# Gated mixture of SwiGLU experts with shared expert and residual

A Trainium2 kernel in Tile, and a series of changes to it. Each change is traced through the code, then its result is given.

The kernel adds to `x` a gated sum of expert MLPs and one shared MLP, each a silu of the gate product times the up product, followed by the down product. It regroups the matmuls into hubs, batches and chains that combine blocks of weights and activations, so that fewer products are needed. The `items` loop calls `begin`, `pre`, `R2` and the `d_stage` generators. These record each operation in a `Plan` with its read and write views, and `Plan.order` chooses the order in which the operations are issued to PE, DVE, ACT, POOL and SP. Weights sit in `raw` and `rawd`, activations and most features in tagged SBUF rings, and partial products in the PSUM pools `ps_g` and `ps_o`. The framework adds the semaphores and gives each tile its slot at its first write.

## The inputs

The reference program's inputs, by name, type and shape:

~~~text
x: float32 [8, 512, 256]
fside_Bx8_0: float32 [8, 8]
condB_sharedgateprob: float32 [8]
L0_cond_Wg: float32 [8, 256, 1024]
L0_cond_Wu: float32 [8, 256, 1024]
L0_cond_Wd: float32 [8, 1024, 256]
L0_cond_Sg: float32 [256, 1024]
L0_cond_Su: float32 [256, 1024]
L0_cond_Sd: float32 [1024, 256]
~~~

## The kernel

This version passes the check below. Parts that the changes do not touch are left out, as marked.

~~~python
import bisect
import re
from contextlib import ExitStack
from functools import partial
import numpy as np
import concourse.bass as bass
import concourse.tile as tile
from concourse import mybir
from concourse.bass import ts
from concourse.masks import make_identity
from concourse._compat import with_exitstack
F32 = mybir.dt.float32
AF = mybir.ActivationFunctionType
ALU = mybir.AluOpType
PSUM = bass.MemoryType.PSUM
class Buf:
    def __init__(self, plan, pool, shape, dtype, name, tag=None, bufs=None, psum=False):
        self.plan, self.pool, self.args = plan, pool, (shape, dtype)
        self.kw = {"name": name, **({"tag": tag} if tag else {}), **({"bufs": bufs} if bufs else {})}
        self.psum, self.name = psum, name
        self.ring = None
        if tag is not None and bufs:
            self.ring = plan.rings.setdefault((id(pool), tag), Ring(bufs))
        self.last, self.readers, self.ops = {}, {}, []
        self.number = None
        self.tile = None
        n = 1
        for k in shape[1:]:
            n *= k
        if psum:
            at = np.zeros(n, np.int32)
        else:
            at = np.arange(n, dtype=np.int32) // 128
        parts = 1 if psum else 4
        at = at[None] + np.arange(parts, dtype=np.int32)[:, None] * (n // 128 + 1)
        self.shadow = at.reshape([parts, *shape[1:]])
    def real(self):
        if self.tile is None:
            self.tile = self.pool.tile(*self.args, **self.kw)
        return self.tile
class Ring:
    def __init__(self, bufs):
        self.bufs, self.tiles = bufs, []
        self.next, self.free = 0, [0.0] * bufs
class View:
    def __init__(self, buf, shadow, steps):
        self.buf, self.shadow, self.steps = buf, shadow, steps
        self._cells = None
    @property
    def shape(self):
        return (128, *self.shadow.shape[1:])
    def __getitem__(self, at):
        at = at if isinstance(at, tuple) else (at,)
        at = tuple(slice(x.start, x.start + x.size) if isinstance(x, bass.DynSlice) else x for x in at)
        first = at[0]
        parts = self.buf.shadow.shape[0]
        if first != slice(None):
            first = slice(0, 1) if parts == 1 else slice(first.start // 32, -(-first.stop // 32))
        return View(self.buf, self.shadow[(first, *at[1:])], [*self.steps, ("__getitem__", (at,), {})])
    def _later(self, what, a, kw):
        v = View(self.buf, self.shadow, [*self.steps, (what, a, kw)])
        v._cells = self.cells()
        return v
    def rearrange(self, *a, **kw):
        v = self._later("rearrange", a, kw)
        left, right = (re.findall(r"\([^)]*\)|\w+", side) for side in a[0].split("->"))
        names, sizes = [], []
        for item, n in zip(left, self.shape):
            parts = item.strip("()").split()
            known = [kw.get(p) for p in parts]
            rest = n
            for x in known:
                rest //= x or 1
            names += parts
            sizes += [rest if x is None else x for x in known]
        sizes[0] = self.shadow.shape[0]
        shadow = self.shadow.reshape(sizes)
        if not any("(" in item for item in right):
            v.shadow = shadow.transpose([names.index(n) for n in right])
            v._cells = None
        return v
    def unsqueeze(self, *a):
        return self._later("unsqueeze", a, {})
    def to_broadcast(self, *a):
        return self._later("to_broadcast", a, {})
    def size(self):
        n = 1
        for k in self.shadow.shape[1:]:
            n *= k
        return n
    def run(self):
        n = 1
        for k, step in zip(self.shadow.shape[:0:-1], self.shadow.strides[:0:-1]):
            if step != 4 * n:
                break
            n *= k
        return 4 * n
    def cells(self):
        if self._cells is None:
            self._cells = np.unique(self.shadow).tolist()
        return self._cells
    def real(self):
        t = self.buf.real()
        for what, a, kw in self.steps:
            t = getattr(t, what)(*a, **kw)
        return t
class Op:
    __slots__ = (
        "n", "engine", "took", "hold", "call", "before", "after", "tiles", "bufs", "lock", "left",
        "ready", "slack", "start", "end", "work", "soon",
    )
class Plan:
    AFTER = {"DVE": 35.0, "ACT": 35.0, "POOL": 80.0, "PE": 55.0, "SP": 30.0}
    def __init__(self):
        self.ops, self.rings = [], {}
    def pool(self, pool, psum=False, bufs=1):
        return PlannedPool(self, pool, psum, bufs)
    def add(self, engine, took, hold, call, writes, reads, lock=False, work=None):
        op = Op()
        op.n, op.engine, op.took, op.hold, op.call = len(self.ops), engine, took, hold, call
        op.before, op.after, op.tiles, op.bufs, op.lock, op.work = set(), [], [], set(), lock, work
        for v, write in [(v, True) for v in writes] + [(v, False) for v in reads]:
            buf = v.buf
            op.bufs.add(buf)
            if buf.number is None and buf.ring is not None:
                ring = buf.ring
                buf.number = len(ring.tiles)
                ring.tiles.append(buf)
            write |= buf.psum
            for c in v.cells():
                last = buf.last.get(c)
                if last is not None:
                    op.before.add(last)
                if write:
                    op.before.update(buf.readers.get(c, ()))
        for v in reads:
            for c in v.cells():
                v.buf.readers.setdefault(c, []).append(op)
        for v in (*writes, *(v for v in reads if v.buf.psum)):
            for c in v.cells():
                v.buf.last[c] = op
                v.buf.readers[c] = []
        op.before.discard(op)
        for buf in op.bufs:
            buf.ops.append(op)
        for b in op.before:
            b.after.append(op)
        op.tiles = [buf for buf in op.bufs if buf.ring is not None]
        self.ops.append(op)
        return op
    def slacks(self):
        t = 0.0
        for op in self.ops:
            if op.engine == "PE":
                op.slack = t
                t += op.hold
            else:
                op.slack = None
        end = t + 20000.0
        later = {}
        for ring in self.rings.values():
            for k in range(ring.bufs, len(ring.tiles)):
                first = ring.tiles[k].ops[0]
                for op in ring.tiles[k - ring.bufs].ops:
                    if op is not first:
                        later.setdefault(op.n, []).append(first)
        for op in reversed(self.ops):
            s = end if op.slack is None else op.slack
            for nxt in op.after + later.get(op.n, []):
                if nxt.n > op.n:
                    s = min(s, nxt.slack - op.took - self.AFTER[nxt.engine])
            op.slack = s
    def order(self):
        self.slacks()
        engines = ("PE", "DVE", "ACT", "POOL", "SP")
        free = dict.fromkeys(engines, 0.0)
        waiting = {e: [] for e in engines}
        accessed = {}
        for op in self.ops:
            op.left = len(op.before)
            op.ready = 0.0
            if not op.left:
                waiting[op.engine].append(op)
        for ring in self.rings.values():
            for buf in ring.tiles:
                accessed[buf] = len(buf.ops)
        lock_free, lock_by = 0.0, None
        rings = {True: 0.0, False: 0.0}
        heavy = []
        done = []
        while len(done) < len(self.ops):
            best = None
            for e in engines:
                found = None
                could = []
                for op in waiting[e]:
# ... lines 197 to 200 left out
                    t = max([t, *(buf.ring.free[0] for buf in new)])
                    wait = op.lock and lock_by != e and lock_free > t
                    could.append((lock_free if wait else t, wait, op))
                if could:
                    first = min(c[0] for c in could)
# ... lines 206 to 222 left out
            if op.work is not None:
# ... lines 224 to 230 left out
                else:
                    left, at = op.work[0], begin
                    for a, b in heavy:
                        if b <= at or left <= 0:
                            continue
                        if at < a:
                            d = min(left, a - at)
                            left, at = left - d, at + d
                        if left > 0:
                            d = min(left, (b - at) * op.work[2])
                            left, at = left - d, at + d / op.work[2]
                    fin = at + left
                    op.end = fin + (1250.0 if op.hold < 400.0 else 1900.0)
                rings[own] = fin
            else:
                op.end = t + op.took
            if op.lock:
                lock_free, lock_by = t + op.hold, e
            done.append(op)
            for buf in op.bufs:
                if buf in accessed:
                    accessed[buf] -= 1
                    if not accessed[buf]:
                        bisect.insort(buf.ring.free, max(o.end for o in buf.ops) + 40.0)
            for nxt in op.after:
                nxt.left -= 1
                if nxt.engine == e and op.work is None:
# ... lines 258 to 261 left out
                if not nxt.left:
                    waiting[nxt.engine].append(nxt)
        return done
class PlannedPool:
    def __init__(self, plan, pool, psum, bufs):
        self.plan, self.pool, self.psum, self.bufs = plan, pool, psum, bufs
    def tile(self, shape, dtype, name, tag=None, bufs=None):
        n = bufs or self.bufs
        buf = Buf(self.plan, self.pool, list(shape), dtype, name, tag, n if tag else None, self.psum)
        return View(buf, buf.shadow, [])
class Engine:
    PSUM = {"DVE": (160.0, 1.03, 83.0), "ACT": (164.0, 0.836, 94.0)}
    SBUF = {"DVE": (141.0, 1.043, 83.0), "ACT": (191.0, 0.848, 94.0), "POOL": (186.0, 2.12, 44.0)}
    def __init__(self, plan, name, real):
        self._plan, self._name, self._real = plan, name, real
    def __getattr__(self, what):
        def called(*a, **kw):
            views = [x for x in (*a, *kw.values()) if isinstance(x, View)]
            out = a[0]
            writes = [out] if isinstance(out, View) else []
            reads = [v for v in views if v is not out]
            def call():
                r = [x.real() if isinstance(x, View) else x for x in a]
                k = {n: x.real() if isinstance(x, View) else x for n, x in kw.items()}
                return getattr(self._real, what)(*r, **k)
            return self._note(what, call, out, writes, reads, kw)
        return called
    def _note(self, what, call, out, writes, reads, kw):
        e = self._name
        if what == "dma_start":
# ... lines 292 to 328 left out
):
# ... lines 330 to 337 left out
    B, S, D = x.shape
    E, _, F = Wg.shape
    P = 128
    HF = S // 2
    NT = S // P
    NE = E + 1
    NI = 4
    NR = 5
    NH = B // NI
    CI = (0.0, 1.0, -1.0, 2.0)
    SPS = {"01": (1, 0), "02": (0, 2), "12": (1, 2), "03": (3, 0), "13": (3, 1), "23": (3, 2)}
    def cof(r, s):
        return CI[r] + 0.5 * s
    def pick(t, a, b=None):
        if b is None:
            return t[:, a : a + 1]
        step = b - a
        stop = b + (1 if step > 0 else -1)
        return t[:, a : (None if stop < 0 else stop) : step]
    def pool(name, bufs=1, **kw):
        made = ctx.enter_context(tc.tile_pool(name=name, bufs=bufs, **kw))
        return PlannedPool(plan, made, kw.get("space") == PSUM, bufs)
    const = pool("const")
    xpool = pool("x", 4)
    fpool = pool("f", 2)
    hpool = pool("h", 6)
    apool = pool("ap", 1)
    spool = pool("s", 3)
    dpool = pool("d", 2)
    xxpool = pool("xx", 2)
    vpool = pool("V", 2)
    dram = pool("dram", 1, space=bass.MemoryType.DRAM)
    ps_g = pool("ps_g", 3, space=PSUM)
    ps_o = pool("ps_o", 1, space=PSUM)
    raw = const.tile([P, 2 * NR, 2, 2, P], F32, name="raw")
    rawd = const.tile([P, NI, 2, 2, P], F32, name="rawd")
    Pt = const.tile([P, 2, 8, HF], F32, name="Pt")
    Dt = const.tile([P, 2, 8, HF], F32, name="Dt")
    NCH = 9
    sums = const.tile([P, NCH, 4, HF], F32, name="sums")
    ident = Dt[:, 1, 7, :P]
    plan.add("POOL", 2000.0, 2000.0, lambda: make_identity(nc, ident.real()), [ident], [])
    coef = const.tile([P, NE, B], F32, name="coef")
    gt = Dt[:, 1, 6, : B * E].rearrange("p (b e) -> p b e", e=E)
    sgt = const.tile([P, B], F32, name="sgt")
    def load_gates():
        ac.dma_start(
            gt.rearrange("p b e -> p (b e)"),
            gates.rearrange("b e -> (b e)").partition_broadcast(P),
        )
        ac.dma_start(sgt, shared_gate.partition_broadcast(P))
    def make_coef():
        rest = const.tile([P, B], F32, name="rest")
        gp.tensor_scalar(rest, sgt, -1.0, 1.0, ALU.mult, ALU.add)
        for e in range(E):
            gp.tensor_tensor(coef[:, e, :], gt[:, :, e], rest, ALU.mult)
        gp.tensor_copy(coef[:, E, :], sgt)
    def weights(e):
        return (Wg[e], Wu[e], Wd[e]) if e < E else (Sg, Su, Sd)
# ... lines 397 to 399 left out
    for h in range(NH):
        for e in range(NE):
# ... lines 402 to 404 left out
            u.name = f"{h}_{e}"
            u.x, u.hub, u.rows, u.cols, u.h_, u.X, u.Ud, u.Wd, u.V = {}, {}, {}, {}, {}, {}, {}, {}, {}
            u.chain = {}
            units.append(u)
    free_sums = list(range(NCH))
    xd, xs, xhub = {}, {}, {}
    def slot(u, r, s=0):
        return 2 * ((NI * u.n + r) % NR) + s
    def load_raw(u, r):
        for m in range(2):
            w = weights(u.e)[m].rearrange("(k p) (s r f) -> r s p k f", p=P, s=2, f=P)
            for s in range(2):
                sp.dma_start(raw[:, slot(u, r, s), m], w[r, s], run=512)
    def make_at(u, r):
        tmp = fpool.tile([P, 2, 2, P], F32, tag="tmp", name=f"at{u.name}_{r}", bufs=1)
        for s in range(2):
            if cof(r, s) != 0.0:
                ac.mul(tmp[:, s], raw[:, slot(u, r, s), :, 0], cof(r, s))
        s0 = 0 if cof(r, 0) != 0.0 else 1
        A = raw[:, slot(u, r, s0) : slot(u, r, 2), :, 1]
        gp.tensor_tensor(A, A, tmp[:, s0:], ALU.add)
    def load_d(u, i):
        w = weights(u.e)[2].rearrange("(g i p) (o f) -> i p g o f", p=P, g=2, o=2)
        sp.dma_start(rawd[:, i], w[i], run=512)
    def make_ad(u, i):
        c = CI[i]
        a, A = rawd[:, i, :, 0], rawd[:, i, :, 1]
        if c == 0.0:
            return
        if c not in (1.0, -1.0):
            tmp = fpool.tile([P, 2, P], F32, tag="tmp", name=f"ad{u.name}_{i}", bufs=1)
            ac.mul(tmp, a, c)
            a, c = tmp, 1.0
        gp.tensor_tensor(A, A, a, ALU.add if c == 1.0 else ALU.subtract)
    def d_forms(u, key):
        i, j = SPS[key]
        d = CI[i] - CI[j]
        U = dpool.tile([P, 2, P], F32, tag="ud", name=f"ud{u.name}_{key}")
        W = dpool.tile([P, 2, 2, P], F32, tag="wd", name=f"wd{u.name}_{key}")
# ... lines 444 to 452 left out
    class Batch:
        def __init__(self, u, name):
            self.u, self.name = u, name
            key, kind = name[:-1], name[-1]
            self.key, self.kind = key, kind
            if kind == "s":
                r = int(key)
                self.pairs = (((r, 1), (r, 0)),)
            else:
                i, j = SPS[key]
                self.ij = i, j
                if kind == "a":
                    self.pairs = (((i, 0), (j, 0)), ((i, 1), (j, 1)))
                else:
                    self.pairs = (((i, 1), (j, 0)), ((i, 0), (j, 1)))
            self.n = len(self.pairs)
            self.I = [2 * p[0][0] + p[0][1] for p in self.pairs]
            self.J = [2 * p[1][0] + p[1][1] for p in self.pairs]
            self.rI = [slot(u, *p[0]) for p in self.pairs]
            self.rJ = [slot(u, *p[1]) for p in self.pairs]
            self.d = [cof(*p[0]) - cof(*p[1]) for p in self.pairs]
            self.bank1, self.other, self.sg = {}, {}, {}
            self.full = f"{u.name}_{name}"
    def u_form(b):
        b.U = fpool.tile([P, 2, 2, P], F32, tag="u", name=f"u{b.full}")[:, : b.n]
        gp.tensor_tensor(
            b.U, pick(raw, *b.rI)[:, :, :, 1], pick(raw, *b.rJ)[:, :, :, 1], ALU.subtract
        )
    def w_form(b):
        b.W = fpool.tile([P, 2, 2, 2, P], F32, tag="w", name=f"w{b.full}", bufs=3)
        for n, what in enumerate((b.rI, b.rJ)):
            a, W = pick(raw, *what)[:, :, :, 0], b.W[:, n, : b.n]
            if b.d[0] == b.d[-1]:
                if b.d[0] != 1.0:
                    ac.mul(W, a, b.d[0])
                    a = W
            else:
                for k in range(2):
                    ac.mul(W[:, k], a[:, k], b.d[k])
                a = W
            if n == 0:
                gp.tensor_tensor(W, b.U, a, ALU.subtract)
            else:
                gp.tensor_tensor(W, a, b.U, ALU.subtract)
    def half(t, s):
        return t[:, s * HF : (s + 1) * HF]
    def x_forms(b, v, bb, xt):
        if b.kind == "a":
            (i, _), (j, _) = b.pairs[0]
            ve.tensor_sub(v, xt[i][:, 0], xt[j][:, 0])
            if b.d[0] != 1.0:
                ac.mul(v, v, 1.0 / b.d[0])
            ve.tensor_add(bb[:, 0], v, xt[j][:, 1])
            gp.tensor_tensor(bb[:, 1], v, xt[i][:, 1], ALU.add)
            return
        for n in range(b.n):
            (i, si), (j, sj) = b.pairs[n]
            ve.tensor_sub(half(v, n), half(xt[i][:, 0], si), half(xt[j][:, 0], sj))
            if b.d[n] != 1.0:
                ac.mul(half(v, n), half(v, n), 1.0 / b.d[n])
            ve.tensor_add(half(bb[:, 0], n), half(v, n), half(xt[j][:, 1], sj))
            gp.tensor_tensor(half(bb[:, 1], n), half(v, n), half(xt[i][:, 1], si), ALU.add)
    def x_v(b):
        b.v = fpool.tile([P, S], F32, tag="v", name=f"v{b.full}")
        if (b.u.h, b.name) in xs:
            sp.dma_start(b.v[:, : b.n * HF], xs[b.u.h, b.name][:, 0])
    def x_b(b):
        b.b = fpool.tile([P, 2, S], F32, tag="b", name=f"b{b.full}")
        at = b.u.h, b.name
        if at in xs:
            sp.dma_start(b.b[:, :, : b.n * HF], xs[at][:, 1:3])
        else:
            x_forms(b, b.v, b.b, {r: xhub[0, r] for r in range(NI) if (0, r) in xhub})
            to = xs[at] = dram.tile([P, 3, b.n * HF], F32, tag=f"xs{at[0]}_{at[1]}", name=f"xs{at[0]}_{at[1]}")
            sp.dma_start(to[:, 0], b.v[:, : b.n * HF])
            sp.dma_start(to[:, 1:3], b.b[:, :, : b.n * HF])
    def new_bank(m, name):
        return ps_g.tile([P, S], F32, tag=f"g{m}", name=name)
    def two(t):
        return t.rearrange("p (s c) -> p s c", s=2)
    def cells(t, b, m, which):
        return t[:, :, which[0]] if b.kind == "s" else pick(t[:, m], *which)
    def seed(b, m):
        if b.kind == "s" and m == 0:
            return
        bank = b.bank1[m] = new_bank(m, f"c1_{b.full}_{m}")
        ac.copy(two(bank), cells(Pt, b, m, b.J))
        ve.tensor_sub(two(bank), two(bank), cells(Pt, b, m, b.I))
    def products(b, bank, w, rhs, m):
        for n in range(2):
            one = (w[:, 0, n], half(rhs, 0)) if b.kind == "s" else (w[:, n, m], half(rhs, n))
            pe.matmul(half(bank, n), *one, start=False, stop=True, skip_group_check=True)
    def R1(b, m):
        products(b, b.bank1[1 if b.kind == "s" else m], b.U, b.v, m)
    def open_other(b, m):
        if b.kind == "s" and m == 0:
            return
        bank = b.bank1[m]
        other = b.other[m] = new_bank(0 if b.kind == "s" else m, f"c0_{b.full}_{m}")
        ve.tensor_sub(two(other), cells(Dt, b, m, b.J), two(bank))
    def silu(b, key, at):
        b.sg[key] = spool.tile([P, S], F32, tag="sg", name=f"sg{b.full}{key}")
        ac.activation(b.sg[key][:, : at.shape[-1]], at, AF.Silu)
    def feature(b, key, to, up, row):
        u = b.u
        one = b.kind == "s"
        ve.scalar_tensor_tensor(
            to, half(b.sg[key], 0) if one else two(b.sg[key]),
            coef[:, u.e, NI * u.h + row : NI * u.h + row + 1],
            up if one else two(up), ALU.mult, ALU.mult,
        )
    def R2(b, m, n):
# ... lines 565 to 568 left out
        if n == 1:
            ve.tensor_add(two(bank), two(bank), cells(Dt, b, m, b.I))
        if b.kind == "s":
            row = int(b.key)
            silu(b, n, half(bank, 0))
            feature(b, n, sums[:, u.rows[row], 2 - n], half(bank, 1), row)
            return
        if m == 0:
            silu(b, n, bank)
            return
        if (b.key, n) not in u.h_:
            u.h_[b.key, n] = hpool.tile([P, 4, HF], F32, tag="h", name=f"h{n}_{b.full}")
        slots = (0, 3) if b.kind == "a" else (2, 1) if n == 0 else (1, 2)
        to = pick(u.h_[b.key, n], *slots)
        if n == 0:
            feature(b, n, to, bank, b.ij[1])
        else:
            feature(b, n, two(bank), bank, b.ij[0])
            ac.copy(to, two(bank))
            if b.kind == "a":
                u.X[b.key] = xxpool.tile([P, 4, HF], F32, tag="xx", name=f"X{b.key}_{u.name}")
            ve.tensor_sub(pick(u.X[b.key], *slots), two(bank), pick(u.h_[b.key, 0], *slots))
        if n == 1 and b.kind == "b":
            jobs.extend((u, what, G[0] + DELAY[b.key], job) for what, job in make_sums(u, b.key))
    class Hub:
        def __init__(self, u, r):
            self.u, self.r = u, r
            self.bank, self.sg = {}, {}
            self.full = f"{u.name}_{r}"
            self.kind, self.n = "h", 2
    def x_hub(hub):
        at = hub.u.h, hub.r
        if hub.u.n > 1:
            xhub[at] = xpool.tile([P, 2, S], F32, tag="x", name=f"x{hub.full}")
            sp.dma_start(xhub[at], xd[at])
        hub.x = xhub[at]
    def P_step(hub, m):
        r = hub.r
        bank = hub.bank[m] = new_bank(m, f"cd_{hub.full}_{m}")
        for s in range(2):
            pe.matmul(
                half(bank, s), raw[:, slot(hub.u, r, s), m, 0], half(hub.x[:, 0], s),
                start=s == 0, stop=True, skip_group_check=True,
            )
        ac.copy(Pt[:, m, 2 * r : 2 * r + 2], two(bank))
# ... lines 614 to 628 left out
    def tile_of(key):
        acc[key] = apool.tile([P, S], F32, tag=f"acc{key[0]}{key[1]}", name=f"acc{key[0]}{key[1]}_{key[2]}")
        return acc[key]
    def put(key, bank, s):
        if key not in acc:
            if s == 1.0:
                ac.copy(tile_of(key), bank)
            else:
                ac.mul(tile_of(key), bank, s)
        elif s == 1.0:
            ve.tensor_add(acc[key], bank, acc[key])
        elif s == -1.0:
            ve.tensor_sub(acc[key], acc[key], bank)
        else:
            ve.scalar_tensor_tensor(acc[key], bank, s, acc[key], ALU.mult, ALU.add)
    def flush(u, n):
        while any(job[0] is u and n in job[1] for job in jobs):
            jobs.pop(0)[-1]()
    vd = {}
    def v_tile(u, key):
        v = vpool.tile([P, S], F32, tag="V", name=f"V{key}_{u.name}")
        if not u.opens:
            sp.dma_start(v, vd[key])
        return v
    def add_V(u, key, v, bank):
        if u.closes:
            return ve.tensor_add(bank, bank, v)
        if u.opens:
            ac.copy(v, bank)
        else:
            ve.tensor_add(v, v, bank)
        late.append((G[0] + 5, key, u, v))
    late = []
    def store_V(limit):
        while late and late[0][0] <= limit:
            _, key, u, v = late.pop(0)
            vd[key] = dram.tile([P, S], F32, tag=f"V{key}_{u.n % 2}", name=f"Vd{key}_{u.name}")
            sp.dma_start(vd[key], v)
    def add(to, a, b):
        gp.tensor_tensor(to, a, b, ALU.add)
    DELAY = {"01": 7, "02": 7, "12": 4, "03": 4, "13": 4, "23": 4}
    BY_DMA = ("12", "13", "23")
    def make_sums(u, key):
        i, j = SPS[key]
        h0, h1 = u.h_[key, 0], u.h_[key, 1]
        if key in BY_DMA:
            def both(n, l, t):
                gp.dma_start(
                    pick(sums, n, l), t.unsqueeze(1).to_broadcast([P, 2, 4, HF]), accum_op=ALU.add
                )
            for (n, l, t) in ((i, j, h0), (j, i, h1)):
                yield (("p", n), ("q", l)), partial(both, u.rows[n], u.cols[l], t)
            return
        todo = [("q", j, h0), ("q", i, h1), ("p", i, h0), ("p", j, h1)]
        todo.sort(key=lambda job: (job[1], job[0] == "p"))
        for what, n, t in todo:
            if what == "p":
                to = at = u.rows[n]
            elif n in u.cols:
                to = at = u.cols[n]
            else:
                to, at = free_sums.pop(0), u.rows[n]
                u.cols[n] = to
            yield ((what, n),), partial(add, sums[:, to], sums[:, at], t)
    def group(t, g):
        return t[:, 2 * g : 2 * g + 2]
    def d_stage(u, what, key, k):
        if what in "rts":
            i, j = SPS[key]
            d = CI[i] - CI[j]
            if what == "r":
                u.chain[key] = ps_o.tile([P, S], F32, tag=f"po{k}", name=f"ch{key}_{u.name}")
            bank = u.chain[key]
            w, t = {
                "r": (u.Wd[key][:, 0], u.h_[key, 0]),
                "t": (u.Ud[key], u.X.get(key)),
                "s": (u.Wd[key][:, 1], u.h_[key, 1]),
            }[what]
            for g in range(2):
                pe.matmul(
                    two(bank), w[:, g], group(t, g),
                    start=what == "r" and g == 0, stop=True, skip_group_check=True,
                )
                if g == 0:
                    yield
            if what == "r":
                put(("B", j, u.h), bank, 1.0)
                u.V[key] = v_tile(u, key)
            elif what == "t":
                put(("B", i, u.h), bank, -1.0)
            else:
                add_V(u, key, u.V[key], bank)
            if what == "s" and u.closes:
                put(("b", i, u.h), bank, 1.0 / d)
                put(("b", j, u.h), bank, -1.0 / d)
                put(("B", i, u.h), bank, 1.0)
                done.add((u.h, key))
        else:
            i = key
            flush(u, (what, i))
            bank = ps_o.tile([P, S], F32, tag=f"po{k}", name=f"{what}{i}_{u.name}")
            name = ("b" if what == "p" else "B"), i, u.h
            full = name in acc and what == "p"
            if full:
                ac.copy(bank, acc[name])
            at = u.rows[i] if what == "p" else u.cols[i]
            for g in range(2):
                pe.matmul(
                    two(bank), rawd[:, i, g, 0 if what == "p" else 1], group(sums[:, at], g),
                    start=not full and g == 0, stop=True, skip_group_check=True,
                )
                if g == 0:
                    yield
            if full:
                ac.copy(acc[name], bank)
            else:
                put(name, bank, 1.0)
            free_sums.append(at)
            if u.closes:
                done.add((u.h, what, i))
        if u.closes:
            for n in range(NI):
                need = {(u.h, "p", n), (u.h, "q", n)} | {(u.h, k) for k, v in SPS.items() if n in v}
                if need <= done and (u.h, n) not in closed:
                    closed.add((u.h, n))
                    close_row(u.h, n)
        yield
    done, closed = set(), set()
    def residual(u, r):
        xt = u.hubs[r].x
        b, Bt = acc["b", r, u.h], acc["B", r, u.h]
        ve.tensor_add(b, b, xt[:, 0])
        if CI[r] != 0.0:
            ve.scalar_tensor_tensor(Bt, xt[:, 0], CI[r], Bt, ALU.mult, ALU.add)
        for s in range(2):
            c = cof(r, s)
            if c != 0.0:
                ve.scalar_tensor_tensor(half(b, s), half(xt[:, 1], s), c, half(b, s), ALU.mult, ALU.add)
            ve.scalar_tensor_tensor(
                half(Bt, s), half(xt[:, 1], s), 1.0 + CI[r] * c, half(Bt, s), ALU.mult, ALU.add
            )
    def close_row(h, i):
        b, Bt = acc.pop(("b", i, h)), acc.pop(("B", i, h))
        if CI[i] != 0.0:
            ve.scalar_tensor_tensor(Bt, b, -CI[i], Bt, ALU.mult, ALU.add)
        if h + 1 < NH:
            t = xpool.tile([P, S // 32, 2, 32], F32, tag="x", name=f"to{h}_{i}")
            for k, a in enumerate((b, Bt)):
                ve.transpose(t[:, :, k], a.rearrange("p (c d) -> p c d", d=32))
            to = out[NI * h + i].rearrange("s (k q d) -> q s k d", k=2, d=32)
            for q in range(4):
                sp.dma_start(to[q], t[ts(q, 32)], run=128)
        else:
            t = xpool.tile([P, 2, S], F32, tag="x", name=f"to{h}_{i}")
            to = out[NI * h + i].rearrange("(c r t) d -> r t c d", r=32, t=NT)
            for k, a in enumerate((b, Bt)):
                ve.transpose(t[:, k], a)
                for q in range(4):
                    sp.dma_start(
                        to[:, :, :, ts(4 * k + q, 32)],
                        t[ts(q, 32), k].rearrange("r (t c d) -> r t c d", t=NT, d=32),
                        run=128,
                    )
    loaded = {}
    def load_rows(b):
        t = loaded[b] = const_rows(b)
        for c in range(2):
            sp.dma_start(
                t[:, 2 * c : 2 * c + 2], x[b].rearrange("(p t) d -> p t d", t=NT)[:, 2 * c : 2 * c + 2, :]
            )
    def const_rows(b):
        return sums[:, 4 + b]
    def turn_rows(r):
        xt = xhub[0, r] = xpool.tile([P, 2, S], F32, tag="x", name=f"x0_{r}")
        for k in (1, 0):
            pt = ps_o.tile([P, S], F32, tag=f"po{k}", name=f"pt{r}_{k}")
# ... lines 805 to 818 left out
        xd[0, r] = dram.tile([P, 2, S], F32, tag=f"xd0_{r}", name=f"xd0_{r}")
        sp.dma_start(xd[0, r], xt)
    BATCHES = [k + c for k in SPS for c in "ab"] + [f"{r}s" for r in range(NI)]
    def prepare(h):
        for r in range(NI):
            to = xd[h, r] = dram.tile([P, 2, S], F32, tag=f"xd{h}_{r}", name=f"xd{h}_{r}")
            rows = xpool.tile([P, 2, S], F32, tag="x", name=f"xin{h}_{r}")
            at = x[NI * h + r].rearrange("(c r t) d -> r t c d", r=32, t=NT)
            for k in (1, 0):
                for q in range(4):
                    sp.dma_start(
                        rows[ts(q, 32), k].rearrange("r (t c d) -> r t c d", t=NT, d=32),
                        at[:, :, :, ts(4 * k + q, 32)],
                        run=128,
                    )
            yield
            yield
            both = xpool.tile([P, 2, S], F32, tag="x", name=f"xt{h}_{r}")
            ve.transpose(both[:, 1], rows[:, 1])
            yield
            ve.transpose(both[:, 0], rows[:, 0])
            for s in range(2):
                c = cof(r, s)
                if c != 0.0:
                    y = half(both[:, 0], s)
                    ve.scalar_tensor_tensor(y, half(both[:, 1], s), -c, y, ALU.mult, ALU.add)
            yield
            sp.dma_start(to, both)
            yield
        for name in BATCHES:
            b = Batch(units[NE * h], name)
            to = dram.tile([P, 3, b.n * HF], F32, tag=f"xs{h}_{name}", name=f"xs{h}_{name}")
            at = {}
            for n in sorted({p[0] for q in b.pairs for p in q}):
                at[n] = xpool.tile([P, 2, S], F32, tag="x", name=f"xf{h}_{name}_{n}")
                sp.dma_start(at[n], xd[h, n])
            yield
            yield
            for n in range(b.n):
                (i, si), (j, sj) = b.pairs[n]
                v = half(at[j][:, 0], sj)
                b0, b1 = half(at[j][:, 1], sj), half(at[i][:, 1], si)
                gp.tensor_tensor(v, half(at[i][:, 0], si), v, ALU.subtract)
                ac.mul(v, v, 1.0 / b.d[n])
                gp.tensor_tensor(b0, b0, v, ALU.add)
                gp.tensor_tensor(b1, b1, v, ALU.add)
                for k, t in enumerate((v, b0, b1)):
                    sp.dma_start(half(to[:, k], n), t)
                yield
            xs[h, name] = to
            yield
    def touch_banks():
        zero = const.tile([P, P], mybir.dt.bfloat16, name="zero")
        ve.memset(zero, 0.0)
        warm = const.tile([P, 1], F32, name="warm")
        ac.activation(warm, ident[:, 0:1], AF.Silu)
        for pl, tag, n in ((ps_g, "g0", 3), (ps_g, "g1", 3), (ps_o, "po0", 1), (ps_o, "po1", 1)):
            for k in range(n):
                bank = pl.tile([P, S], F32, tag=tag, name=f"touch{tag}{k}")
                pe.matmul(
                    bank.rearrange("p (n f) -> p n f", f=P), zero,
                    zero.unsqueeze(1).to_broadcast([P, S // P, P]), start=True, stop=True,
                )
    SEQ = "01a 01b h2 02a 2s 02b 12a h3 12b 3s 03a 03b 13a h0' 13b 0s' 23a h1' 23b 1s'".split()
    items = []
    def item(u, what):
        if what[0] == "h":
            hub = Hub(u, int(what[1]))
            u.hubs[hub.r] = hub
            items.append(hub)
        else:
            items.append(Batch(u, what))
# ... lines 891 to 902 left out
    EVEN = "r23' t23' s23' r01 t01 s01 r02 t02 s02 r03 t03 s03 q0".split()
    ODD = "p1' q1' p2' q2' p3' q3' r12 t12 s12 p0 r13 t13 s13".split()
    PERIOD = 100.0
# ... lines 906 to 914 left out
    G = [0]
# ... lines 916 to 919 left out
    def place(n, k, half_):
        return base[n] + PERIOD / 26 * k + PERIOD / 52 * half_
    LEAD = 2
    def d_events(n, k, u, what, key):
        if what == "r":
            i, j = SPS[key]
            if key == "01":
                load = (0, 1)
            else:
                load = {"02": (2,), "03": (3,)}.get(key, ())
            for i in load:
                make_ad(u, i)
            d_forms(u, key)
# ... lines 933 to 948 left out
    AHEAD = {"01": 4}
    def ahead_d(limit):
        while lpos[0] < len(stages):
            n, k, u, what, key = stages[lpos[0]]
            if n not in base or place(n, k, 0) - AHEAD.get(key, 8) > limit:
                return
            d_events(n, k, u, what, key)
            lpos[0] += 1
# ... lines 957 to 961 left out
    def load_ahead(limit):
        while cpos[0] < len(loads):
            n, k, u, i = loads[cpos[0]]
            if n not in base or place(n, k, 0) > limit:
                return
            load_d(u, i)
            cpos[0] += 1
    prep = [None, 0]
    next_job = [0]
    TURN_AT = {0: 1, 4: 2, 5: 3}
    def tick():
# ... lines 973 to 977 left out
        run_d(g)
        if jobs and g >= max(next_job[0], jobs[0][2]):
            jobs.pop(0)[-1]()
            next_job[0] = g + 1.5
        if prep[0] is not None and g >= prep[1]:
            next(prep[0], None)
            prep[1] = g + 7
    def begin(k):
        it = items[k]
        for u in units:
            if u.first == k:
                base[u.n] = G[0]
                if u.n == 1:
                    prep[0] = prepare(1)
        if k in TURN_AT:
            turn_rows(TURN_AT[k])
        if k + 1 < len(items) and items[k + 1].kind == "h":
            make_at(items[k + 1].u, items[k + 1].r)
        if k + 2 < len(items):
            nxt = items[k + 2]
            if nxt.kind == "h":
                x_hub(nxt)
            else:
                u_form(nxt)
                w_form(nxt)
                x_v(nxt)
        if k + 1 < len(items):
            nxt = items[k + 1]
            if nxt.kind != "h":
                x_b(nxt)
                for key, n, r in (("03b", 1, 1), ("13b", 1, 2), ("23b", 1, 3), ("23b", 2, 0)):
                    if nxt.name == key and nxt.u.n + n < len(units):
                        load_raw(units[nxt.u.n + n], r)
    def pre(k, m):
        if k >= len(items):
            return
        it = items[k]
        if it.kind == "h":
            P_step(it, m)
        elif it.kind != "s" or m == 1:
            R1(it, m)
        else:
            return
        tick()
    def seeded(b, m):
        if b is not None and b.kind != "h":
            seed(b, m)
    def opened(b, m):
        if b is not None and b.kind != "h":
            open_other(b, m)
# ... lines 1028 to 1044 left out
    for k, it in enumerate(items):
        begin(k)
        nxt, then = (items[k + n] if k + n < len(items) else None for n in (1, 2))
        if it.kind == "h":
            for m in range(2):
                Q_step(it, m)
                tick()
                if k == 0 and m == 0:
                    seeded(nxt, 1)
                pre(k + 1, m)
                opened(nxt, m)
                seeded(then, m)
            if it.u.e == 4:
                residual(it.u, it.r)
        else:
            one = it.kind == "s"
            for m in range(2):
                pre(k + 1, m)
                if nxt is not None and nxt.kind == "s":
                    opened(nxt, m)
                if one:
                    opened(nxt, m)
                    R2(it, 1, m)
                    seeded(then, m)
                    tick()
# ... lines 1070 to 1081 left out
    T = mybir.EngineType
# ... lines 1083 to 1085 left out
_INS = [
# ... lines 1087 to 1096 left out
_OUTS = [((8, 512, 256), "float32")]
def kernel(**inputs):
# ... lines 1099 to 1105 left out
    for name in _INS:
        a = _np.ascontiguousarray(inputs[name])
        arrays[f"in_{name}_dram"] = a
        args.append(nc.dram_tensor(f"in_{name}_dram", a.shape, _mybir.dt.from_np(a.dtype), kind="ExternalInput").ap())
    for i, (shape, dtype) in enumerate(_OUTS):
        dt = _mybir.dt.from_np(_np.dtype(dtype))
        args.append(nc.dram_tensor(f"out_{i}_dram", shape, dt, kind="ExternalOutput").ap())
# ... lines 1113 to 1118 left out
~~~

## The check

Each version is built for the chip and then run in the instruction-level simulator with its race detector on. The run must end, and the outputs must be finite and agree with the reference within bounds. A version can fail by a data race (a PSUM bank conflict among them), a semaphore race, a deadlock, NaN or inf, wrong values, a read of memory that it has not written, or a refusal by the build. The simulator fills memory that was never written with NaN and refuses most reads of bytes that still belong to an earlier tile. Tile gives a tile its slot at its first write; tiles of one tag take their slots in the order in which the code first writes them, while other ready work may be reordered; a deadlock over slots is found when the kernel is built.

## Change 1, to the kernel above

~~~diff
--- before.py
+++ after.py
@@ -488,7 +488,7 @@
                     a = W
             else:
                 for k in range(2):
-                    ac.mul(W[:, k], a[:, k], b.d[k])
+                    ac.mul(W[:, :, k], a[:, :, k], b.d[k])
                 a = W
             if n == 0:
                 gp.tensor_tensor(W, b.U, a, ALU.subtract)
@@ -496,36 +496,43 @@
                 gp.tensor_tensor(W, a, b.U, ALU.subtract)
     def half(t, s):
         return t[:, s * HF : (s + 1) * HF]
+    turned = [0]
     def x_forms(b, v, bb, xt):
+        bank = ps_o.tile([P, S], F32, tag=f"po{(turned[0]+1) % 2}", name=f"y{b.full}")
+        turned[0] += 1
         if b.kind == "a":
-            (i, _), (j, _) = b.pairs[0]
-            ve.tensor_sub(v, xt[i][:, 0], xt[j][:, 0])
-            if b.d[0] != 1.0:
-                ac.mul(v, v, 1.0 / b.d[0])
-            ve.tensor_add(bb[:, 0], v, xt[j][:, 1])
-            gp.tensor_tensor(bb[:, 1], v, xt[i][:, 1], ALU.add)
-            return
-        for n in range(b.n):
-            (i, si), (j, sj) = b.pairs[n]
-            ve.tensor_sub(half(v, n), half(xt[i][:, 0], si), half(xt[j][:, 0], sj))
-            if b.d[n] != 1.0:
-                ac.mul(half(v, n), half(v, n), 1.0 / b.d[n])
-            ve.tensor_add(half(bb[:, 0], n), half(v, n), half(xt[j][:, 1], sj))
-            gp.tensor_tensor(half(bb[:, 1], n), half(v, n), half(xt[i][:, 1], si), ALU.add)
+            parts = [(lambda t: t, lambda t: t)]
+        else:
+            parts = [(partial(half, s=p[0][1]), partial(half, s=p[1][1])) for p in b.pairs]
+        for n, (of_i, of_j) in enumerate(parts):
+            (i, _), (j, _) = b.pairs[n]
+            at = (lambda t: t) if b.kind == "a" else partial(half, s=n)
+            y, d = at(bank), b.d[n]
+            ac.copy(y, of_i(xt[i][:, 0]))
+            ve.tensor_sub(y, y, of_j(xt[j][:, 0]))
+            if d == 1.0:
+                ac.copy(at(v), y)
+                ve.tensor_add(at(bb[:, 0]), y, of_j(xt[j][:, 1]))
+            else:
+                ac.mul(at(v), y, 1.0 / d)
+                ve.scalar_tensor_tensor(at(bb[:, 0]), y, 1.0 / d, of_j(xt[j][:, 1]), ALU.mult, ALU.add)
+            gp.tensor_tensor(at(bb[:, 1]), at(v), of_i(xt[i][:, 1]), ALU.add)
     def x_v(b):
         b.v = fpool.tile([P, S], F32, tag="v", name=f"v{b.full}")
-        if (b.u.h, b.name) in xs:
-            sp.dma_start(b.v[:, : b.n * HF], xs[b.u.h, b.name][:, 0])
-    def x_b(b):
-        b.b = fpool.tile([P, 2, S], F32, tag="b", name=f"b{b.full}")
         at = b.u.h, b.name
         if at in xs:
-            sp.dma_start(b.b[:, :, : b.n * HF], xs[at][:, 1:3])
+            sp.dma_start(b.v[:, : b.n * HF], xs[at][:, 0])
         else:
+            b.b = fpool.tile([P, 2, S], F32, tag="b", name=f"b{b.full}")
             x_forms(b, b.v, b.b, {r: xhub[0, r] for r in range(NI) if (0, r) in xhub})
             to = xs[at] = dram.tile([P, 3, b.n * HF], F32, tag=f"xs{at[0]}_{at[1]}", name=f"xs{at[0]}_{at[1]}")
             sp.dma_start(to[:, 0], b.v[:, : b.n * HF])
             sp.dma_start(to[:, 1:3], b.b[:, :, : b.n * HF])
+    def x_b(b):
+        if hasattr(b, "b"):
+            return
+        b.b = fpool.tile([P, 2, S], F32, tag="b", name=f"b{b.full}")
+        sp.dma_start(b.b[:, :, : b.n * HF], xs[b.u.h, b.name][:, 1:3])
     def new_bank(m, name):
         return ps_g.tile([P, S], F32, tag=f"g{m}", name=name)
     def two(t):
~~~

The change moves `x_forms` from `x_b` into `x_v`, builds its differences in a `ps_o` bank, and re-indexes the unequal-`d` scaling in `w_form`. Two things are to be checked: whether `W[:, :, k]` and `a[:, :, k]` select the pair to which `b.d[k]` belongs, and whether each new `po0`/`po1` tile can get its single slot among the `d_stage` and `turn_rows` banks.

`raw` is `[P, 2 * NR, 2, 2, P]`, so `pick(raw, *what)[:, :, :, 0]` has the axes partition, pair, `m` (gate or up weight) and column. `W = b.W[:, n, : b.n]` has the same axes, and `products` reads a paired form as `w[:, n, m]`, pair first. `b.d` holds one value per entry of `b.pairs`. For `01b` the pairs are ((1, 1), (0, 0)) and ((1, 0), (0, 1)), so `b.d` is 1.5 and 0.5 and the unequal branch runs.

`W[:, :, k]` fixes axis 2, which is `m`. Both gate forms are scaled by 1.5 and both up forms by 0.5, although pair 0's up form needs 1.5 and pair 1's gate form needs 0.5. Every element is written, so nothing stays NaN.

In `x_forms`, `ac.copy(y, ...)` opens the `po` tile, and its last read comes before the function asks for another. A `d_stage` chain holding that tag reads features whose own `x_forms` came earlier, so it does not wait for this tile. The sums formed there are the old ones. The "b" batches of every unit carry wrongly scaled weights into output 0.

Verdict: it gives wrong values.

Result: the version gave wrong values.

~~~text
output 0 (8, 512, 256): relative error 4.792e-01 (under 2e-2 is asked for); farthest at (1, 170, 3): -4.742209434509277 for -0.22736042737960815
~~~

## Change 2, to the kernel above

~~~diff
--- before.py
+++ after.py
@@ -126,7 +126,6 @@
                 ring = buf.ring
                 buf.number = len(ring.tiles)
                 ring.tiles.append(buf)
-            write |= buf.psum
             for c in v.cells():
                 last = buf.last.get(c)
                 if last is not None:
@@ -136,7 +135,7 @@
         for v in reads:
             for c in v.cells():
                 v.buf.readers.setdefault(c, []).append(op)
-        for v in (*writes, *(v for v in reads if v.buf.psum)):
+        for v in writes:
             for c in v.cells():
                 v.buf.last[c] = op
                 v.buf.readers[c] = []
@@ -240,7 +239,7 @@
                             d = min(left, (b - at) * op.work[2])
                             left, at = left - d, at + d / op.work[2]
                     fin = at + left
-                    op.end = fin + (1250.0 if op.hold < 400.0 else 1900.0)
+                    op.end = fin + 900.0
                 rings[own] = fin
             else:
                 op.end = t + op.took
@@ -363,8 +362,8 @@
     hpool = pool("h", 6)
     apool = pool("ap", 1)
     spool = pool("s", 3)
-    dpool = pool("d", 2)
-    xxpool = pool("xx", 2)
+    dpool = pool("d", 3)
+    xxpool = pool("xx", 3)
     vpool = pool("V", 2)
     dram = pool("dram", 1, space=bass.MemoryType.DRAM)
     ps_g = pool("ps_g", 3, space=PSUM)
@@ -414,7 +413,7 @@
         for m in range(2):
             w = weights(u.e)[m].rearrange("(k p) (s r f) -> r s p k f", p=P, s=2, f=P)
             for s in range(2):
-                sp.dma_start(raw[:, slot(u, r, s), m], w[r, s], run=512)
+                sp.dma_start(raw[:, slot(u, r, s), m], w[r, s])
     def make_at(u, r):
         tmp = fpool.tile([P, 2, 2, P], F32, tag="tmp", name=f"at{u.name}_{r}", bufs=1)
         for s in range(2):
@@ -425,7 +424,7 @@
         gp.tensor_tensor(A, A, tmp[:, s0:], ALU.add)
     def load_d(u, i):
         w = weights(u.e)[2].rearrange("(g i p) (o f) -> i p g o f", p=P, g=2, o=2)
-        sp.dma_start(rawd[:, i], w[i], run=512)
+        sp.dma_start(rawd[:, i], w[i])
     def make_ad(u, i):
         c = CI[i]
         a, A = rawd[:, i, :, 0], rawd[:, i, :, 1]
@@ -579,15 +578,7 @@
         if (b.key, n) not in u.h_:
             u.h_[b.key, n] = hpool.tile([P, 4, HF], F32, tag="h", name=f"h{n}_{b.full}")
         slots = (0, 3) if b.kind == "a" else (2, 1) if n == 0 else (1, 2)
-        to = pick(u.h_[b.key, n], *slots)
-        if n == 0:
-            feature(b, n, to, bank, b.ij[1])
-        else:
-            feature(b, n, two(bank), bank, b.ij[0])
-            ac.copy(to, two(bank))
-            if b.kind == "a":
-                u.X[b.key] = xxpool.tile([P, 4, HF], F32, tag="xx", name=f"X{b.key}_{u.name}")
-            ve.tensor_sub(pick(u.X[b.key], *slots), two(bank), pick(u.h_[b.key, 0], *slots))
+        feature(b, n, pick(u.h_[b.key, n], *slots), bank, b.ij[1 - n])
         if n == 1 and b.kind == "b":
             jobs.extend((u, what, G[0] + DELAY[b.key], job) for what, job in make_sums(u, b.key))
     class Hub:
@@ -644,6 +635,10 @@
     def flush(u, n):
         while any(job[0] is u and n in job[1] for job in jobs):
             jobs.pop(0)[-1]()
+    def make_X(u, key):
+        for g in range(2):
+            X = u.X[key, g] = xxpool.tile([P, 2, HF], F32, tag="xx", name=f"X{key}{g}_{u.name}")
+            ve.tensor_sub(X, group(u.h_[key, 1], g), group(u.h_[key, 0], g))
     vd = {}
     def v_tile(u, key):
         v = vpool.tile([P, S], F32, tag="V", name=f"V{key}_{u.name}")
@@ -701,18 +696,19 @@
             bank = u.chain[key]
             w, t = {
                 "r": (u.Wd[key][:, 0], u.h_[key, 0]),
-                "t": (u.Ud[key], u.X.get(key)),
+                "t": (u.Ud[key], None),
                 "s": (u.Wd[key][:, 1], u.h_[key, 1]),
             }[what]
             for g in range(2):
                 pe.matmul(
-                    two(bank), w[:, g], group(t, g),
+                    two(bank), w[:, g], u.X[key, g] if what == "t" else group(t, g),
                     start=what == "r" and g == 0, stop=True, skip_group_check=True,
                 )
                 if g == 0:
                     yield
             if what == "r":
                 put(("B", j, u.h), bank, 1.0)
+                make_X(u, key)
                 u.V[key] = v_tile(u, key)
             elif what == "t":
                 put(("B", i, u.h), bank, -1.0)
@@ -777,7 +773,7 @@
                 ve.transpose(t[:, :, k], a.rearrange("p (c d) -> p c d", d=32))
             to = out[NI * h + i].rearrange("s (k q d) -> q s k d", k=2, d=32)
             for q in range(4):
-                sp.dma_start(to[q], t[ts(q, 32)], run=128)
+                sp.dma_start(to[q], t[ts(q, 32)])
         else:
             t = xpool.tile([P, 2, S], F32, tag="x", name=f"to{h}_{i}")
             to = out[NI * h + i].rearrange("(c r t) d -> r t c d", r=32, t=NT)
@@ -787,7 +783,6 @@
                     sp.dma_start(
                         to[:, :, :, ts(4 * k + q, 32)],
                         t[ts(q, 32), k].rearrange("r (t c d) -> r t c d", t=NT, d=32),
-                        run=128,
                     )
     loaded = {}
     def load_rows(b):
@@ -829,7 +824,6 @@
                     sp.dma_start(
                         rows[ts(q, 32), k].rearrange("r (t c d) -> r t c d", t=NT, d=32),
                         at[:, :, :, ts(4 * k + q, 32)],
-                        run=128,
                     )
             yield
             yield
@@ -858,10 +852,10 @@
                 (i, si), (j, sj) = b.pairs[n]
                 v = half(at[j][:, 0], sj)
                 b0, b1 = half(at[j][:, 1], sj), half(at[i][:, 1], si)
-                gp.tensor_tensor(v, half(at[i][:, 0], si), v, ALU.subtract)
+                ve.tensor_sub(v, half(at[i][:, 0], si), v)
                 ac.mul(v, v, 1.0 / b.d[n])
-                gp.tensor_tensor(b0, b0, v, ALU.add)
-                gp.tensor_tensor(b1, b1, v, ALU.add)
+                ve.tensor_add(b0, b0, v)
+                ve.tensor_add(b1, b1, v)
                 for k, t in enumerate((v, b0, b1)):
                     sp.dma_start(half(to[:, k], n), t)
                 yield
@@ -981,7 +975,7 @@
             next_job[0] = g + 1.5
         if prep[0] is not None and g >= prep[1]:
             next(prep[0], None)
-            prep[1] = g + 7
+            prep[1] = g + 6
     def begin(k):
         it = items[k]
         for u in units:
~~~

The change stops `Plan.add` ordering PSUM reads as writes, retunes estimates and pools, and replaces `X` with two halves made by `make_X` at stage "r". Two things are to be checked: whether every pair of PSUM accesses that needs an order still has one, and whether `u.h_[key, 1]` is fully written when `make_X` reads it, with three "xx" slots sufficing for the halves.

The shadow of a PSUM `Buf` is one part of zeros, so all its views share cell 0. In `add` a read still takes `buf.last` as predecessor, and a write takes `buf.last` and all of `buf.readers`. Every pair with a write keeps its edge; only two reads lose theirs, and neither alters the bank. The Trainium skill's PSUM page says that two engines reading one bank collide, but the framework serialises same-bank accesses of a tile in whatever order `Plan` issues them.

`R2` fills `h_[key, 1]` at slots 0 and 3 from "a", 1 and 2 from "b". `make_X` runs after the yield of "r". With two ticks per hub or "s" and those of `pre`, `PERIOD = 100.0` leaves four for each pair batch of `SEQ`. The closest case is `13b`: it ends at tick 77, and the second half of "r13", eleventh of thirteen, falls at 78.8 or later.

Chains 02 and 12 can want four halves of three slots. The fourth waits for the first, freed by a "t02" matmul that reads only earlier halves, so the ring turns.

Verdict: it passes the check.

Result: the version passed the check.

## Change 3, to the kernel above

~~~diff
--- before.py
+++ after.py
@@ -739,6 +739,8 @@
                 )
                 if g == 0:
                     yield
+            if u.e == 3:
+                residual(units[u.n + 1].hubs[i].x, i, what, bank)
             if full:
                 ac.copy(acc[name], bank)
             else:
@@ -754,22 +756,25 @@
                     close_row(u.h, n)
         yield
     done, closed = set(), set()
-    def residual(u, r):
-        xt = u.hubs[r].x
-        b, Bt = acc["b", r, u.h], acc["B", r, u.h]
-        ve.tensor_add(b, b, xt[:, 0])
-        if CI[r] != 0.0:
-            ve.scalar_tensor_tensor(Bt, xt[:, 0], CI[r], Bt, ALU.mult, ALU.add)
-        for s in range(2):
-            c = cof(r, s)
+    def residual(xt, r, what, bank):
+        main = 1.0 if what == "p" else CI[r]
+        if main == 1.0:
+            ve.tensor_add(bank, bank, xt[:, 0])
+        elif main != 0.0:
+            ve.scalar_tensor_tensor(bank, xt[:, 0], main, bank, ALU.mult, ALU.add)
+        cs = [cof(r, s) if what == "p" else 1.0 + CI[r] * cof(r, s) for s in range(2)]
+        if cs == [1.0, 1.0]:
+            ve.tensor_add(bank, bank, xt[:, 1])
+            return
+        for s, c in enumerate(cs):
             if c != 0.0:
-                ve.scalar_tensor_tensor(half(b, s), half(xt[:, 1], s), c, half(b, s), ALU.mult, ALU.add)
-            ve.scalar_tensor_tensor(
-                half(Bt, s), half(xt[:, 1], s), 1.0 + CI[r] * c, half(Bt, s), ALU.mult, ALU.add
-            )
+                ve.scalar_tensor_tensor(half(bank, s), half(xt[:, 1], s), c, half(bank, s), ALU.mult, ALU.add)
     def close_row(h, i):
         b, Bt = acc.pop(("b", i, h)), acc.pop(("B", i, h))
-        if CI[i] != 0.0:
+        if h + 1 < NH:
+            for _ in range(int(abs(CI[i]))):
+                gp.tensor_tensor(Bt, Bt, b, ALU.subtract if CI[i] > 0 else ALU.add)
+        elif CI[i] != 0.0:
             ve.scalar_tensor_tensor(Bt, b, -CI[i], Bt, ALU.mult, ALU.add)
         if h + 1 < NH:
             t = xpool.tile([P, S // 32, 2, 32], F32, tag="x", name=f"to{h}_{i}")
@@ -840,8 +845,9 @@
             for s in range(2):
                 c = cof(r, s)
                 if c != 0.0:
-                    y = half(both[:, 0], s)
-                    ve.scalar_tensor_tensor(y, half(both[:, 1], s), -c, y, ALU.mult, ALU.add)
+                    y, z = half(both[:, 0], s), half(rows[:, 1], s)
+                    ac.mul(z, half(both[:, 1], s), -c)
+                    gp.tensor_tensor(y, y, z, ALU.add)
             yield
             sp.dma_start(to, both)
             yield
@@ -1054,8 +1060,6 @@
                 pre(k + 1, m)
                 opened(nxt, m)
                 seeded(then, m)
-            if it.u.e == 4:
-                residual(it.u, it.r)
         else:
             one = it.kind == "s"
             for m in range(2):
~~~

The change adds the residual into the "p" and "q" PSUM banks of units with `u.e == 3`, and rewrites arithmetic in `close_row` and `prepare`. Two things are to be checked: whether `x_hub` has set `units[u.n + 1].hubs[i].x` before each such `d_stage` reads it, and whether the four "x" slots of `xpool` can still turn over with that tile held until this read.

`begin(k)` calls `x_hub` for `items[k + 2]`, which sets `hub.x`; primed hubs in `SEQ` belong to the next unit. For `h0'` that is the start of `03b`, tick 56 of 100, while "p0", tenth of thirteen in `ODD`, falls at 69 or later and "q0" after it. `h1'` is set at tick 77, before the next period's "p1'". `h2` is set at tick 0 of the next period, before "p2'" at 15 or later. `h3` is set at tick 25 of the next period, "p3'" at 30 or later. Each "p" and "q" adds its terms once per `h`, with the old coefficients. `close_row` repeats its POOL step 0, 1, 1 or 2 times, which equals `-CI[i]`.

The tile of `h0'` is held from 56 to the second half of "q0", which falls before 100; `h1'` opens at 77 and its "q1'" ends by 114; `h2` opens at 100 and `h3` at 125. At most two hub tiles are held at once, and `prepare` holds at most two, so the four slots suffice and a new tile waits only for reads placed earlier in the code. In `prepare`, `z` overwrites `rows[:, 1]` after its transpose.

Verdict: it passes the check.

Result: the version passed the check.
